# A change to a kernel

A Trainium2 kernel in raw Bass. Each change is traced through the code before it is run; then its result is given, and at the end why.

## The inputs

From the reference program:

~~~python
kernel_name = 'mk_adaln_ffn_d2_seqx_r4_a8d78d'
~~~

The reference program's inputs, by name, type and shape:

~~~text
x: float32 [8, 512, 256]
itok_B_0_3: int32 [8]
itok_B_0_8: int32 [8]
L0_cond_lora_A: float32 [4, 16, 256]
L0_cond_lora_B: float32 [4, 256, 16]
L0_cond_lang_embed: float32 [4, 256]
L0_ffn_clip_x: float32 [1]
L0_ffn_clip_down: float32 [1]
L0_ffn_w_gate: float32 [704, 256]
L0_ffn_w_up: float32 [704, 256]
L0_ffn_w_down: float32 [256, 704]
L1_cond_W1: float32 [10, 256, 64]
L1_cond_b1: float32 [10, 64]
L1_cond_W2: float32 [10, 64, 256]
L1_cond_b2: float32 [10, 256]
L1_cond_gamma: float32 [10, 256]
L1_cond_beta: float32 [10, 256]
L1_ffn_Wr: float32 [256, 9]
L1_ffn_Wg: float32 [9, 256, 704]
L1_ffn_Wu: float32 [9, 256, 704]
L1_ffn_Wd: float32 [9, 704, 256]
~~~

## The kernel

This version passes the check below. Parts that the changes do not touch are left out, as marked.

~~~python
from contextlib import ExitStack
import concourse.bass as bass
from concourse import mybir
P = 128
T = 4096
H = 256
I = 704
NB = 8
E = 9
REG = T + P
TILES = T * 2 // P + E - 1
DUMMY = E * REG
ROWS = DUMMY + P
PAY = 260
EW = 4 * I + 6 * H
MAGIC = 12582912.0
ALU = mybir.AluOpType
ACT = mybir.ActivationFunctionType
F32 = mybir.dt.float32
BF16 = mybir.dt.bfloat16
I32 = mybir.dt.int32
F16 = mybir.dt.float16
AX = mybir.AxisListType.X
AXY = mybir.AxisListType.XY
RMAX = bass.bass_isa.ReduceOp.max
CW = [P] * 5 + [I - 5 * P]
PW = [2 * I, 2 * I, 6 * H]
EXPO = 0x7F800000
SLOT = 6 * H
class Queues:
    def __init__(self, nc, ctx):
        self.nc, self.ctx = nc, ctx
        self.lists = {k: [] for k in ("pe", "act", "dve", "pool", "sp")}
        self.sems, self.count = {}, {}
        self.seen = {k: {} for k in self.lists}
    def wait(self, eng, marks):
        for name, value in marks:
            if self.seen[eng].get(name, 0) < value:
                self.seen[eng][name] = value
                s = self.sems[name]
                self.lists[eng].append(lambda e, s=s, v=value: e.wait_ge(s, v))
    def put(self, eng, name, waits, build, by=1):
        self.wait(eng, [w for w in waits if w is not None])
        if name is None:
            self.lists[eng].append(build)
            return None
        if name not in self.sems:
            self.sems[name] = self.ctx.enter_context(self.nc.semaphore("s_" + name))
            self.count[name] = 0
        self.count[name] += by
        s = self.sems[name]
        self.lists[eng].append(lambda e: build(e).then_inc(s, by))
        return (name, self.count[name])
    def dma(self, eng, name, waits, build):
        return self.put(eng, name, waits, build, 16)
def build_program(nc, x, xT, id0, id1, loraA, loraB, emb, clips, wg, wu, wd, W1, b1, W2, b2, gam, bet,
                  Wr, Wg, Wu, Wd, out):
    ctx = ExitStack()
    with ctx:
        q = Queues(nc, ctx)
        put, dma = q.put, q.dma
        Ws = nc.dram_tensor("halves", (E, P, EW), F32, kind="Internal").ap()
        Xs = nc.dram_tensor("rows", (ROWS, PAY), F32, kind="Internal").ap()
        big = ctx.enter_context(nc.sbuf_tensor("big", [P, E * EW], F32))
        small = ctx.enter_context(nc.sbuf_tensor("small", [P, 14000], F32))
        ps = ctx.enter_context(nc.psum_tensor("ps", [P, 8, 512], F32))
# ... lines 67 to 86 left out
        ident = carve(small, a, [P])
        onesf = carve(small, a, [P])
        identb = carve(small, a, [P], BF16)
# ... lines 90 to 92 left out
        RB = carve(small, a, [E])
# ... lines 94 to 101 left out
        ids = carve(small, a, [16], I32)
# ... lines 103 to 105 left out
        swg = carve(small, a, [3, 6])
        rwg = carve(small, a, [3, 6])
        cs = carve(small, a, [2, 6])
        mx = carve(small, a, [NB])
        hmx = carve(small, a, [NB])
        SD = carve(small, a, [H])
        wdT = carve(small, a, [6, H], BF16)
        WrS = carve(small, a, [2, E])
        padT = carve(small, a, [PAY])
# ... lines 115 to 120 left out
        xin = carve(small, a, [2, 2, 512])
        AT = carve(small, a, [NB, 32])
        BT = carve(small, a, [NB, H])
        embS = carve(small, a, [NB, 2])
        tT = carve(small, a, [2, 512])
        xq = carve(small, a, [2, 1024], BF16)
        wgT = carve(small, a, [2, 6 * P], BF16)
        wuT = carve(small, a, [2, 6 * P], BF16)
        sgb = carve(small, a, [4, 512])
        ub = carve(small, a, [2, 512])
        dg = carve(small, a, [P])
# ... lines 132 to 150 left out
        nm = carve(small, a, [2, 2])
# ... lines 152 to 162 left out
        OH = carve(small, a, [2, 36], BF16)
# ... lines 164 to 166 left out
        GE = carve(small, a, [TILES, E])
        GA = carve(small, a, [TILES, E])
# ... lines 169 to 171 left out
        U = [carve(small, a, [TILES]) for _ in range(3)]
# ... lines 173 to 181 left out
        yw = [carve(small, a, [H]) for _ in range(3)]
        wt = [carve(small, a, [4]) for _ in range(4)]
        xc = [carve(small, a, [5]) for _ in range(6)]
        hc = [carve(small, a, [4]) for _ in range(4)]
        identh = carve(small, a, [P], F16)
        assert a[0] <= 14000, a
        hB = bigf[:, 0:8 * 3072].rearrange("p (b c n) -> p b c n", b=8, c=6)
        cT = bigf[:, 8 * 3072:8 * 3072 + 8192].rearrange("p (b c) -> p b c", b=8)
        stage = bigf[:, 8 * EW:8 * EW + 4352]
        stg = stage[:, 0:1536].rearrange("p (c n) -> p c n", c=6)
        stu = stage[:, 1536:3072].rearrange("p (c n) -> p c n", c=6)
        std = bigf[:, 32768:32768 + 1408].rearrange("p (c n) -> p c n", c=2)
        qg = stage[:, 3072:3072 + 768].bitcast(BF16).rearrange("p (c n) -> p c n", c=6)
        qd = stage[:, 0:704].bitcast(BF16).rearrange("p (c n) -> p c n", c=2)
        k0 = put("pool", "const", [], lambda e: e.memset(ident, 0.0))
        put("pool", "const", [], lambda e: e.memset(tri, 0.0))
        put("pool", "const", [], lambda e: e.memset(onesb, 1.0))
        put("pool", "const", [], lambda e: e.memset(onesf, 1.0))
        put("pool", "const", [], lambda e: e.memset(mhalf, -0.5))
        k0 = put("pool", "const", [], lambda e: e.memset(padT, 0.0))
        put("pool", "const", [k0], lambda e: e.affine_select(out=ident, in_=ident, compare_op=ALU.not_equal,
            fill=1.0, base=0, pattern=[[-1, P]], channel_multiplier=1))
        put("pool", "const", [], lambda e: e.affine_select(out=tri, in_=tri, compare_op=ALU.is_ge,
            fill=1.0, base=0, pattern=[[-1, P]], channel_multiplier=1))
        put("pool", "const", [], lambda e: e.iota(D4, [[0, 4], [-1, E]], base=E, channel_multiplier=0,
            allow_small_or_imprecise_dtypes=True))
        put("pool", "const", [], lambda e: e.iota(RB, [[REG, E]], base=0, channel_multiplier=0,
            allow_small_or_imprecise_dtypes=True))
        put("pool", "const", [], lambda e: e.iota(base, [[REG, E]], base=0, channel_multiplier=0,
            allow_small_or_imprecise_dtypes=True))
        put("pool", "const", [], lambda e: e.iota(io72, [[1, TILES]], base=0, channel_multiplier=0,
            allow_small_or_imprecise_dtypes=True))
        put("pool", "const", [], lambda e: e.iota(pcol, [[0, 1]], base=0, channel_multiplier=1,
            allow_small_or_imprecise_dtypes=True))
        k0 = put("pool", "const", [k0], lambda e: e.iota(padT[:, 259:260].bitcast(I32), [[0, 1]], base=T,
                 channel_multiplier=1))
        kid = put("pool", "const", [k0], lambda e: e.tensor_copy(identb, ident))
        for z in (wgT, wuT):
            kz = put("dve", "edge", [], lambda e, z=z: e.memset(z[:, :, I:6 * P], 0.0))
        put("dve", "edge", [], lambda e: e.memset(stg[64:128, 5, :], 1.0))
        kedge = put("dve", "edge", [], lambda e: e.memset(stu[64:128, 5, :], 1.0))
        pieces = [(e_, j) for e_ in (4, 5, 6, 7, 8, 0, 1, 2, 3) for j in range(3)]
        EARLY = 12
        hl, stored = {}, {}
        def slot_in(n):
            o = n * SLOT if n < EARLY else 8 * 3072 + ((n - EARLY) % 3) * SLOT
            return bigf[:, o:o + PW[pieces[n][1]]]
        def col(v, n):
            c = 3 * pieces[n][0] + pieces[n][1]
            return v[:, c:c + 1]
        def halves_out(n):
            e_, j = pieces[n]
            w = PW[j] // 2
            if n < EARLY:
                o = (EARLY + n % 4) * SLOT
                hi, lo = bigf[:, o:o + w], bigf[:, o + w:o + 2 * w]
            else:
                o = e_ * EW + j * I
                hi, lo = bigf[:, o:o + w], bigf[:, o + EW // 2:o + EW // 2 + w]
            return hi.bitcast(F16), lo.bitcast(F16)
        def half_load(n, waits):
            e_, j = pieces[n]
            v, nm = slot_in(n), f"hl{n % 6}"
            waits = [*waits, hl.get(("hi", n - 6)), hl.get(("lo", n - 6))]
            if j < 2:
                hl["in", n] = dma("sp", nm, waits, lambda e: e.dma_start(v, (Wg, Wu)[j][e_]))
            else:
                v3 = v.rearrange("p (c n) -> p c n", c=6)
                dma("sp", nm, waits, lambda e: e.dma_start(v3[:, 0:5, :], Wd[e_, 0:640].rearrange("(c p) n -> p c n", p=P)))
                for r in range(2):
                    hl["in", n] = dma("sp", nm, [], lambda e, r=r: e.dma_start(v3[64 * r:64 * r + 64, 5, :], Wd[e_, 640:704]))
        def half_sum(n, waits):
            v = slot_in(n)
            w = PW[pieces[n][1]]
            o = 7 * EW - 768
            junk = halves_out(n)[0] if n < EARLY else bigf[:, o:o + w // 2].bitcast(F16)
            m = put("act", "hsum", [hl["in", n], stored.get(n - 4) if n < EARLY else hl["sum", n - 1], *waits], lambda e: e.activation(
                junk, v, ACT.Abs, accum_out=col(wsum, n)))
            hl["sum", n] = m
            m = put("pool", "htop", [m], lambda e: e.partition_all_reduce(col(wtop, n), col(wsum, n), P, RMAX))
            hl["top", n] = m
        def pow2(name, waits, top, un, scl):
            m = put("dve", name, waits, lambda e: e.tensor_scalar(un.bitcast(I32), top.bitcast(I32), EXPO, None, ALU.bitwise_and))
            m = put("dve", name, [m], lambda e: e.tensor_scalar(un, un, 2.0 ** -100, 2.0 ** -14, ALU.max, ALU.mult))
            return put("dve", name, [m], lambda e: e.reciprocal(scl, un))
        def half_scale(n):
            hl["sc", n] = pow2("hsc", [hl["top", n]], col(wtop, n), col(wun, n), col(wsc, n))
        def half_hi(n, waits=()):
            hl["hi", n] = put("act", "hhi", [hl["sc", n], *waits], lambda e: e.activation(
                halves_out(n)[0], slot_in(n), ACT.Copy, scale=col(wsc, n)))
        def half_lo(n):
            e_, j = pieces[n]
            w = PW[j]
            hi, lo = halves_out(n)
            hl["lo", n] = m = put("dve", "hlo", [hl["hi", n]], lambda e: e.scalar_tensor_tensor(
                lo, slot_in(n), col(wsc, n), hi, ALU.mult, ALU.subtract))
            if j == 2:
                hl["lo", n] = m = put("dve", "hlo", [m], lambda e: e.tensor_copy(lo[64:128, 5 * H:6 * H], hi[64:128, 5 * H:6 * H]))
            if n >= EARLY:
                return
            o = (EARLY + n % 4) * SLOT
            ov = bigf[:, o:o + w].rearrange("p (a n) -> p a n", a=2)
            dv = Ws[e_].rearrange("p (a n) -> p a n", a=2)[:, :, j * I:j * I + w // 2]
            stored[n] = dma("sp", f"hst{n % 4}", [m], lambda e: e.dma_start(dv, ov))
        dma("sp", "ids", [], lambda e: e.dma_start(ids[0:1, 0:8], id0))
        lid = dma("sp", "ids", [], lambda e: e.dma_start(ids[0:1, 8:16], id1))
        def load_w(name, dst, src):
            dma("sp", name, [], lambda e: e.dma_start(dst[:, 0:5, :], src[0:640].rearrange("(c p) h -> p c h", p=P)))
            return dma("sp", name, [], lambda e: e.dma_start(dst[0:64, 5, :], src[640:704]))
        lg = load_w("wg", stg, wg)
        lu = load_w("wu", stu, wu)
        lx = []
        cdone = [None] * NB
        tdone = [None] * NB
        def load_x(b, waits):
            lx.append(dma("sp", f"xin{b % 2}", waits, lambda e: e.dma_start(
                xin[:, b % 2], xT[:, :, 512 * b:512 * b + 512].rearrange("c p n -> p c n"))))
        load_x(0, [])
        load_x(1, [])
        ld = dma("sp", "wd", [], lambda e: e.dma_start(std, wd.rearrange("(c p) i -> p c i", p=P)))
        dma("sp", "clip", [], lambda e: e.dma_start(cl[:, 0:1], clips[0].partition_broadcast(P)))
        lcl = dma("sp", "clip", [], lambda e: e.dma_start(cl[:, 1:2], clips[1].partition_broadcast(P)))
        for n in range(3):
            half_load(n, [])
        lp = []
        for b in range(NB):
            def three(e, b=b):
                v = e.value_load(ids[0:1, b:b + 1], min_val=0, max_val=3)
                s = q.sems["lora"]
                e.dma_start(AT[:, b:b + 1, :], loraA[bass.ds(v, 1)].rearrange("a p k -> p a k")).then_inc(s, 16)
                e.dma_start(BT[0:16, b:b + 1, :], loraB[bass.ds(v, 1)].rearrange("a r d -> r a d")).then_inc(s, 16)
                return e.dma_start(embS[:, b:b + 1, :], emb[bass.ds(v, 1)].rearrange("a p k -> p a k"))
            if "lora" not in q.sems:
                q.sems["lora"] = ctx.enter_context(nc.semaphore("s_lora"))
                q.count["lora"] = 0
            q.count["lora"] += 32
            m = dma("sp", "lora", [lid], three)
            lp.append(m)
        lora = lp[-1]
        for n in range(3, 6):
            half_load(n, [])
        lwr = dma("sp", "wr", [], lambda e: e.dma_start(WrS, Wr))
        lpad = dma("sp", "pad", [k0], lambda e: e.dma_start(out[T:T + P, :], padT[:, 0:H]))
        lpad = dma("sp", "pad", [k0], lambda e: e.dma_start(Xs[DUMMY:DUMMY + P, :], padT))
        def quant_w(j, st, n, qb, landed, free):
            m = put("dve", "wq", [landed, kedge], lambda e: e.tensor_reduce(swg[:, j, 0:n], st, AX, ALU.max,
                                                                            apply_absolute_value=True))
            m = put("dve", "wq", [m], lambda e: e.tensor_scalar(swg[:, j, 0:n], swg[:, j, 0:n], 1.0 / 127.0,
                                                                None, ALU.mult))
            m = put("dve", "wq", [m], lambda e: e.reciprocal(rwg[:, j, 0:n], swg[:, j, 0:n]))
            for c in range(n):
                k = put("dve", "wq", [m], lambda e, c=c: e.tensor_scalar(st[:, c, :], st[:, c, :], rwg[:, j, c:c + 1],
                                                                         MAGIC, ALU.mult, ALU.add))
            k = put("dve", "wq", [k], lambda e: e.tensor_scalar(st, st, MAGIC + 127.0, MAGIC - 128.0, ALU.min, ALU.max))
            return put("dve", "wq", [k, free], lambda e: e.tensor_scalar(qb, st, MAGIC, None, ALU.subtract))
        psb = [ps[:, 6 + k, :].bitcast(BF16) for k in range(2)]
        ev = None
        turned = None
        for j, (st, landed, dst) in enumerate(((stg, lg, wgT), (stu, lu, wuT))):
            kq = quant_w(j, st, 6, qg, landed, turned)
            if j == 0:
                for n in range(3):
                    half_sum(n, [])
            else:
                for n in range(3):
                    half_scale(n)
                for n in range(2):
                    half_hi(n)
            for k in range(2):
                for c in range(6):
                    w = CW[c]
                    turned = put("pe", "wt", [kq, kid, ev], lambda e, k=k, c=c, w=w: e.transpose(
                        psb[k][:, P * c:P * c + w], qg[0:w, c, P * k:P * k + P], identb[0:w, 0:w]))
            for k in range(2):
                ev = put("act", "wev", [turned], lambda e, k=k, dst=dst: e.activation(dst[:, k, 0:I], psb[k][:, 0:I], ACT.Copy))
        kq = quant_w(2, std, 2, qd, ld, turned)
        for k in range(2):
            for c in range(6):
                w = CW[c]
                turned = put("pe", "wt", [kq, ev], lambda e, k=k, c=c, w=w: e.transpose(
                    psb[k][0:w, P * c:P * c + P], qd[:, k, P * c:P * c + w], identb))
        for k in range(2):
            ev = put("act", "wev", [turned], lambda e, k=k: e.activation(
                wdT[:, 0:5, P * k:P * k + P], psb[k][:, 0:640].rearrange("p (c n) -> p c n", c=5), ACT.Copy))
            ev = put("act", "wev", [turned], lambda e, k=k: e.activation(
                wdT[0:64, 5, P * k:P * k + P], psb[k][0:64, 640:768], ACT.Copy))
        kd = None
        for k in range(2):
            kd = put("dve", "dg", [kq, kid, kd], lambda e, k=k: e.tensor_scalar(dg, ident, swg[:, 2, k:k + 1], None, ALU.mult))
            kd = put("pe", "dgp", [kd, ev], lambda e, k=k: e.matmul(ps[:, 6, P * k:P * k + P], onesf, dg, start=True, stop=True))
        ksd = put("dve", "dg", [kd], lambda e: e.tensor_copy(SD, ps[:, 6, 0:H]))
        ksig = put("act", "sig", [lcl], lambda e: e.activation(sig, cl, ACT.Sigmoid))
        pt, pc = {}, {}
        for i in range(NB + 2):
            if i == 0:
                half_hi(2)
                for n in range(3):
                    half_lo(n)
            n = i + 3
            if n - 1 >= 3 and n - 1 < EARLY:
                half_hi(n - 1)
            if n < EARLY:
                half_sum(n, [])
                half_scale(n)
            if n - 1 >= 3 and n - 1 < EARLY:
                half_lo(n - 1)
            for n in ((6, 7, 8) if i == 0 else (n + 5,)):
                if n < EARLY:
                    half_load(n, [])
            if i < NB:
                b = i
                for k in range(2):
                    pt[b] = put("pe", "pt", [lx[b], lora, tdone[b - 2] if b >= 2 else None],
                                lambda e, b=b, k=k: e.matmul(ps[0:16, b % 2, :], AT[:, b, 16 * k:16 * k + 16],
                                                             xin[:, b % 2, k, :], start=(k == 0), stop=(k == 1)))
                tdone[b] = put("dve", "tT", [pt[b], pc.get(b - 2)],
                               lambda e, b=b: e.tensor_copy(tT[0:16, b % 2, :], ps[0:16, b % 2, :]))
                if b + 2 < NB:
                    load_x(b + 2, [pt[b]])
            if 1 <= i <= NB:
                b = i - 1
                for k in range(2):
                    pc[b] = put("pe", "pc", [tdone[b], cdone[b - 2] if b >= 2 else None],
                                lambda e, b=b, k=k: e.matmul(ps[:, 2 + 2 * (b % 2) + k, :],
                                                             BT[0:16, b, P * k:P * k + P], tT[0:16, b % 2, :],
                                                             start=True, stop=True))
                for k in range(2):
                    cdone[b] = put("act", "cT", [pc[b]], lambda e, b=b, k=k: e.activation(
                        cT[:, b, 512 * k:512 * k + 512], ps[:, 2 + 2 * (b % 2) + k, :], ACT.Identity,
                        bias=embS[:, b, k:k + 1]))
                kmx = put("dve", "mx", [cdone[b]], lambda e, b=b: e.tensor_reduce(
                    mx[:, b:b + 1], cT[:, b, :], AX, ALU.max, apply_absolute_value=True))
        def scale(col, parts, mark, n):
            m = put("dve", "sc", [mark], lambda e: e.tensor_reduce(sc[:, col:col + 1], parts, AX, ALU.max))
            m = put("pool", "par", [m], lambda e: e.partition_all_reduce(sc[:, col + 1:col + 2], sc[:, col:col + 1], P, RMAX))
            m = put("dve", "sc", [m, ksig], lambda e: e.tensor_scalar(sc[:, col:col + 1], sc[:, col + 1:col + 2],
                                                                    sig[:, n:n + 1], 1.0 / 127.0, ALU.mult, ALU.mult))
            return put("dve", "sc", [m], lambda e: e.reciprocal(sc[:, col + 1:col + 2], sc[:, col:col + 1]))
        halved = [stored[n] for n in range(EARLY - 4, EARLY)] + [hl["lo", EARLY - 1]]
        kx = scale(0, mx, kmx, 0)
        for j in range(2):
            kcs = put("dve", "cs", [kx], lambda e, j=j: e.tensor_scalar(cs[:, j, :], swg[:, j, :], sc[:, 0:1], None, ALU.mult))
        S = 16
        first_done = [pc[NB - 1], tdone[NB - 1], cdone[NB - 1]]
        tk = {}
        def mk(kind, s):
            return tk[kind, s] if s >= 0 else None
        def load_l1(b):
            def params(e):
                v = e.value_load(ids[0:1, 8 + b:9 + b], min_val=0, max_val=9)
                r, s_ = b % 3, q.sems[f"par{b % 3}"]
                e.dma_start(W1S[:, r:r + 1, :], W1[bass.ds(v, 1)].rearrange("a p k -> p a k")).then_inc(s_, 16)
                e.dma_start(b1S[0:64, r:r + 1, :], b1[bass.ds(v, 1)].rearrange("a p k -> p a k")).then_inc(s_, 16)
                e.dma_start(W2S[0:64, r:r + 1, :], W2[bass.ds(v, 1)].rearrange("a p k -> p a k")).then_inc(s_, 16)
                e.dma_start(W2S[64:65, r, :], b2[bass.ds(v, 1)]).then_inc(s_, 16)
                e.dma_start(gS[:, r, :], gam[bass.ds(v, 1)].partition_broadcast(P)).then_inc(s_, 16)
                return e.dma_start(bS[:, r, :], bet[bass.ds(v, 1)].partition_broadcast(P))
            name = f"par{b % 3}"
            if name not in q.sems:
                q.sems[name] = ctx.enter_context(nc.semaphore("s_" + name))
                q.count[name] = 0
            q.count[name] += 80
            tk["par", b] = dma("sp", name, [*(first_done if b < 3 else []), mk("beta", 2 * b - 5)], params)
        def load_xk(s):
            tk["xk", s] = dma("sp", f"xk{s % 2}", [*(first_done if s < 2 else []), mk("x1", s - 2)], lambda e: e.dma_start(
                xk[:, s % 2, :].rearrange("p (t n) -> p t n", t=2),
                x[256 * s:256 * s + 256, :].rearrange("(t p) n -> p t n", p=P)))
# ... lines 449 to 451 left out
        for s in range(2):
            load_xk(s)
        xqd, gu_use = {}, {}
        sil, prod, freeu = {}, {}, {}
        def quant_x(b):
            m = put("act", "xm", [kx, cdone[b]], lambda e: e.activation(cT[:, b, :], cT[:, b, :], ACT.Copy, bias=MAGIC,
                                                                       scale=sc[:, 1:2]))
            m = put("dve", "xq", [m, gu_use.get(b - 2)], lambda e: e.tensor_scalar(
                xq[:, b % 2, :], cT[:, b, :], MAGIC + 127.0, MAGIC, ALU.min, ALU.subtract))
            xqd[b] = put("dve", "xq", [m], lambda e: e.tensor_scalar(xq[:, b % 2, :], xq[:, b % 2, :], -128.0, None,
                                                                     ALU.max))
        quant_x(0)
        n = 0
        for b in range(NB):
            for c in range(6):
                w, s = P, n % 4
                first = [kz, *halved, cdone[NB - 1], ev, ksd, tdone[NB - 1], xqd[b]]
                for j, wT in enumerate((wgT, wuT)):
                    for k in range(2):
                        m = put("pe", "gu", [*first, (sil if j == 0 else freeu).get(n - 4)],
                                lambda e, j=j, k=k, wT=wT, w=w, s=s, b=b, c=c: e.matmul(
                                    ps[0:w, 4 * j + s, :], wT[:, k, P * c:P * c + w],
                                    xq[:, b % 2, 512 * k:512 * k + 512], start=(k == 0), stop=(k == 1)))
                gu_use[b] = m
                sil[n] = put("act", "sil", [m, kcs, prod.get(n - 4)], lambda e, w=w, s=s, c=c: e.activation(
                    sgb[0:w, s, :], ps[0:w, s, :], ACT.Silu, scale=cs[0:w, 0, c:c + 1]))
                if c in (0, 2, 4):
                    freeu[n] = k = put("act", "ub", [m, kcs, prod.get(n - 4)], lambda e, s=s, c=c, n_=n // 2: e.activation(
                        ub[:, n_ % 2, :], ps[:, 4 + s, :], ACT.Copy, scale=cs[:, 1, c:c + 1]))
                    prod[n] = put("pool", "prodp", [k, sil[n]], lambda e, s=s, c=c, b=b, n_=n // 2: e.tensor_tensor(
                        hB[:, b, c, :], ub[:, n_ % 2, :], sgb[:, s, :], ALU.mult))
                    pooled = prod[n]
                else:
                    freeu[n] = prod[n] = put("dve", "prod", [sil[n], m, kedge], lambda e, w=w, s=s, c=c, b=b: e.scalar_tensor_tensor(
                        hB[0:w, b, c, :], ps[0:w, 4 + s, :], cs[0:w, 1, c:c + 1], sgb[0:w, s, :], ALU.mult, ALU.mult))
                n += 1
                if c == 1 and b + 1 < NB:
                    quant_x(b + 1)
            khm = put("dve", "hmx", [prod[n - 1], pooled], lambda e, b=b: e.tensor_reduce(hmx[:, b:b + 1], hB[:, b], AXY, ALU.max,
                                                                                 apply_absolute_value=True))
        kh = scale(2, hmx, khm, 1)
        ksd = put("dve", "dg", [kh, ksd], lambda e: e.tensor_scalar(SD, SD, sc[:, 2:3], None, ALU.mult))
        l0 = [kh, gu_use[NB - 1], sil[n - 1]]
        wload = []
        def load_expert(e_, a, z, waits):
            at_ = pieces.index((e_, 0))
            wload.append(dma("sp", f"ew{len(wload)}", [*waits, *(stored[at_ + j] for j in range(3))],
                             lambda e: e.dma_start(bigf[:, e_ * EW + a:e_ * EW + z], Ws[e_][:, a:z])))
        def zone_free(n):
            e_, j = pieces[n]
            return None if e_ == 8 else mk("hq", 2 * ((e_ * EW + EW // 2 + j * I + PW[j] // 2 - 1) // 3072) + 1)
        def st_hy(s):
            v = hB[:, s // 2, :, 256 * (s % 2):256 * (s % 2) + 256]
            tk["hy", s] = put("act", "hy", [kh], lambda e: e.activation(v, v, ACT.Copy, bias=MAGIC, scale=sc[:, 3:4]))
        def st_hq(s):
            v = hB[:, s // 2, :, 256 * (s % 2):256 * (s % 2) + 256]
            m = put("dve", "hq", [mk("hy", s), mk("pd", s - 2), *l0], lambda e: e.tensor_scalar(
                hq[:, s % 2], v, MAGIC + 127.0, MAGIC, ALU.min, ALU.subtract))
            tk["hq", s] = put("dve", "hq", [m], lambda e: e.tensor_scalar(
                hq[:, s % 2], hq[:, s % 2], -128.0, None, ALU.max))
        def st_down(s):
            for t in range(2):
                for c in range(6):
                    w = CW[c]
                    tk["pd", s] = put("pe", "pd", [*l0, mk("hq", s), mk("x1", s - 2)], lambda e, t=t, c=c, w=w: e.matmul(
                        ps[:, s % 2, 256 * t:256 * t + 256], hq[0:w, s % 2, c, P * t:P * t + P], wdT[0:w, c, :],
                        start=(c == 0), stop=(c == 5)))
        def st_x1(s):
            v = x1[:, s % 3, :]
            m = put("dve", "x1", [mk("pd", s), ksd, mk("y", s - 3), mk("xst", s - 3)], lambda e: e.tensor_tensor(
                v.rearrange("p (t n) -> p t n", t=2), ps[:, s % 2, :].rearrange("p (t n) -> p t n", t=2),
                SD.rearrange("p (a n) -> p a n", a=1).to_broadcast([P, 2, H]), ALU.mult))
            tk["x1", s] = put("dve", "x1", [m, mk("xk", s)], lambda e: e.tensor_tensor(v, v, xk[:, s % 2, :], ALU.add))
        def st_xst(s):
            v = x1[:, s % 3, :]
            tk["xst", s] = dma("sp", f"xst{s % 3}", [tk["x1", s]], lambda e: e.dma_start(
                out[256 * s:256 * s + 256, :].rearrange("(t p) n -> p t n", p=P), v.rearrange("p (t n) -> p t n", t=2)))
        def st_px(s):
            for t in range(2):
                for k in range(2):
                    m = put("pe", "px", [tk["x1", s], mk("x1T", s - 1)], lambda e, t=t, k=k: e.transpose(
                        ps[:, 2, 256 * k + P * t:256 * k + P * t + P], x1[:, s % 3, 256 * t + P * k:256 * t + P * k + P], ident))
            tk["px", s] = m
        def st_x1T(s):
            tk["x1T", s] = put("act", "x1T", [mk("px", s), mk("hd", s - 2)], lambda e: e.activation(x1T[:, s % 2, :], ps[:, 2, :], ACT.Copy))
        def st_hd(s):
            b = s // 2
            for k in range(2):
                tk["hd", s] = put("pe", "hd", [mk("x1T", s), mk("par", b), mk("relu", s - 1)], lambda e, k=k: e.matmul(
                    ps[0:64, 3, 0:256], W1S[:, b % 3, 64 * k:64 * k + 64], x1T[:, s % 2, 256 * k:256 * k + 256],
                    start=(k == 0), stop=(k == 1)))
        def st_relu(s):
            b = s // 2
            tk["relu", s] = put("act", "relu", [tk["hd", s], mk("par", b), mk("ad", s - 2)], lambda e: e.activation(
                hT1[0:64, s % 2, :], ps[0:64, 3, 0:256], ACT.Relu, bias=b1S[0:64, b % 3, :]))
        def st_ad(s):
            b = s // 2
            for t in range(2):
                tk["ad", s] = put("pe", "ad", [tk["relu", s], kone, mk("par", b), mk("y", s - 1)], lambda e, t=t: e.matmul(
                    ps[:, 4, 256 * t:256 * t + 256], hT1[0:65, s % 2, P * t:P * t + P], W2S[0:65, b % 3, :],
                    start=True, stop=True))
        def st_ln(s):
            r = s % 2
# ... lines 555 to 566 left out
        def st_nrm(s):
            r = s % 2
            for t in range(2):
                tk["nrm", s] = put("act", "nrm", [mk("rstd", s)], lambda e, t=t: e.activation(
                    yb[:, r, 256 * t:256 * t + 256], yb[:, r, 256 * t:256 * t + 256], ACT.Identity,
                    bias=nb[:, r, t:t + 1], scale=rstd[:, r, t:t + 1]))
# ... lines 573 to 591 left out
        def st_lnT(s):
            tk["lnT", s] = put("act", "lnT", [mk("pl", s), mk("lg", s - 2)], lambda e: e.activation(lnT[:, s % 2, :], ps[:, 5, :], ACT.Copy))
# ... lines 594 to 601 left out
        def bc(v):
            return v.rearrange("p (t a) -> p t a", a=1).to_broadcast([P, 4, E])
        def tt(name, waits, o, i0, i1, op):
            return put("dve", name, waits, lambda e: e.tensor_tensor(o, i0, i1, op))
        def red(name, waits, o, i0, op):
            return put("dve", name, waits, lambda e: e.tensor_reduce(o, i0, AX, op))
        oh1, oh2 = [ohF[:, 36 * k:36 * k + 36].rearrange("p (t n) -> p t n", t=4) for k in range(2)]
        dl, ex = [v[:, 0:36].rearrange("p (t n) -> p t n", t=4) for v in (dlF, exF)]
        posIf = [v.rearrange("p k t -> p (k t)") for v in posI]
        def st_L(b):
            lv = ps[:, 6, 0:64].rearrange("p (t n) -> p t n", t=4)[:, :, 0:E]
            tk["L", b] = put("dve", "rt", [tk["lg", 2 * b + 1], mk("route", b - 1), mk("ex", b - 1)], lambda e:
                             e.tensor_copy(Lg, lv))
# ... lines 615 to 658 left out
        def st_scatter(b, half):
            for t in range(2 * half, 2 * half + 2):
                for k in range(2):
                    tk["sc", b] = dma("pool", f"sc{b % 3}", [tk["route", b], tk["beta", 2 * b + 1]], lambda e, t=t, k=k:
                        e.indirect_dma_start(out=Xs[:, :], out_offset=bass.IndirectOffsetOnAxis(
                            ap=posI[b % 3][:, k, t:t + 1], axis=0), in_=pay[b % 3][:, t, :], in_offset=None))
        for i in range(S + 8):
            def at(lag, f):
                if 0 <= i - lag < S:
                    f(i - lag)
            def piece(lag, f, *more):
                if 0 <= i - lag < 27 - EARLY:
                    f(EARLY + i - lag, *more)
# ... lines 672 to 725 left out
        e72, r72, _ = t72
# ... lines 727 to 747 left out
            def padded(e, e_=e_):
                v = e.value_load(baseI[0:1, e_:e_ + 1], min_val=0, max_val=DUMMY - P)
                return e.dma_start(Xs[bass.ds(v, P), :], padT)
# ... lines 751 to 762 left out
        def load_rows(t):
            def rows(e):
                v = e.value_load(rowI[0:1, t:t + 1], min_val=0, max_val=DUMMY)
                return e.dma_start(xs[t % 9], Xs[bass.ds(v, P), :])
            tk["xs", t] = dma("sp", f"xs{t % 9}", [tab, *rows_ready, mk("add", t - 9)], rows)
        def x_bound(t):
            tk["xa", t] = put("act", "xa", [mk("xs", t), mk("xp", t - 3), mk("xc", t - 6)], lambda e: e.activation(
                xh[t % 3][:, 0, :], xs[t % 9][:, 0:H], ACT.Abs, accum_out=xc[t % 6][:, 0:1]))
        def x_scale(t):
            c = xc[t % 6]
            tk["xsc", t] = pow2("xsc", [mk("xa", t), mk("sg", t - 6), mk("hid", t - 6)], c[:, 0:1], c[:, 1:2], c[:, 2:3])
            put("dve", "xc", [tk["xsc", t], mg], lambda e: e.tensor_scalar(c[:, 3:4], c[:, 1:2], U[0][:, t:t + 1], None, ALU.mult))
            tk["xc", t] = put("dve", "xc", [], lambda e: e.tensor_scalar(c[:, 4:5], c[:, 1:2], U[1][:, t:t + 1], None, ALU.mult))
        def x_hi(t):
            tk["xhi", t] = put("act", "xhi", [mk("xsc", t)], lambda e: e.activation(
                xh[t % 3][:, 0, :], xs[t % 9][:, 0:H], ACT.Copy, scale=xc[t % 6][:, 2:3]))
        def x_lo(t):
            tk["xlo", t] = put("dve", "xlo", [mk("xhi", t), mk("xp", t - 3)], lambda e: e.scalar_tensor_tensor(
                xh[t % 3][:, 1, :], xs[t % 9][:, 0:H], xc[t % 6][:, 2:3], xh[t % 3][:, 0, :], ALU.mult, ALU.subtract))
        psx = ps[:, 6, :].bitcast(F16)
        psh = psf[:, 2048:3072].bitcast(F16)
        def turn_rows(t):
            for k in range(4):
                tk["xp", t] = put("pe", "xp", [mk("xlo", t), mk("xhi", t), kidh, mk("xsT", t - 1)], lambda e, k=k: e.transpose(
                    psx[:, P * k:P * k + P], xh[t % 3][:, k // 2, P * (k % 2):P * (k % 2) + P], identh))
        def evac_rows(t):
            tk["xsT", t] = put("dve", "xsT", [mk("xp", t), mk("up", t - 2)], lambda e: e.tensor_copy(
                xsT[t % 2], psx[:, 0:4 * P].rearrange("p (k n) -> p k n", k=4)))
        off = {}
        def proj(t, j, free):
            def first(e):
                off[t] = e.value_load(offI[0:1, t:t + 1], min_val=0, max_val=(E - 1) * 2 * EW)
            if j == 0:
# ... lines 796 to 802 left out
        def silu(t):
            tk["sg", t] = put("act", "sg", [tk["gate", t], mk("xc", t), mk("hid", t - 2)], lambda e: e.activation(
                sgE[t % 2].rearrange("p (a n) -> p a n", a=2), ps[:, 0:2, 0:352], ACT.Silu, scale=xc[t % 6][:, 3:4]))
        def times(t):
            tk["hid", t] = put("dve", "hid", [mk("sg", t), mk("up", t), mk("hhi", t - 2), mk("hlo", t - 2)],
                               lambda e: e.scalar_tensor_tensor(
                hid[t % 2].rearrange("p (a n) -> p a n", a=2), ps[:, 2:4, 0:352], xc[t % 6][:, 4:5],
                sgE[t % 2].rearrange("p (a n) -> p a n", a=2), ALU.mult, ALU.mult))
        def h_bound(t):
            tk["ha", t] = put("act", "ha", [mk("hid", t), mk("hp", t - 2), mk("yw", t - 4)], lambda e: e.activation(
                hh[t % 2][:, 0:I], hid[t % 2], ACT.Abs, accum_out=hc[t % 4][:, 0:1]))
        def h_scale(t):
            c = hc[t % 4]
            tk["hsc2", t] = pow2("hsc2", [mk("ha", t), mk("yw", t - 4)], c[:, 0:1], c[:, 1:2], c[:, 2:3])
        def h_hi(t):
            tk["hhi", t] = put("act", "hhi2", [mk("hsc2", t)], lambda e: e.activation(
                hh[t % 2][:, 0:I], hid[t % 2], ACT.Copy, scale=hc[t % 4][:, 2:3]))
        def h_lo(t):
            for o, a_, b_ in ((I, 5 * P, I), (6 * P, 0, 5 * P)):
                tk["hlo", t] = put("dve", "hlo2", [mk("hhi", t), mk("hp", t - 2)], lambda e, o=o, a_=a_, b_=b_: e.scalar_tensor_tensor(
                    hh[t % 2][:, o:o + b_ - a_], hid[t % 2][:, a_:b_], hc[t % 4][:, 2:3], hh[t % 2][:, a_:b_],
                    ALU.mult, ALU.subtract))
        def turn_hid(t):
            for c in range(11):
                tk["hp", t] = put("pe", "hp", [mk("hhi", t), mk("hlo", t), mk("hTa", t - 1), mk("hTb", t - 1)], lambda e, c=c: e.transpose(
                    psh[:, P * c:P * c + P], hh[t % 2][:, P * c:P * c + P], identh))
        def evac_hid_a(t):
            tk["hTa", t] = put("act", "hTa", [mk("hp", t), mk("dn", t - 2), mg], lambda e: e.activation(
                hTE[t % 2][:, 0:8, :], psh[:, 0:1024].rearrange("p (c n) -> p c n", c=8), ACT.Copy))
        def evac_hid_b(t):
            tk["hTb", t] = put("dve", "hTb", [mk("hp", t), mk("dn", t - 2), mg], lambda e: e.tensor_copy(
                hTE[t % 2][:, 8:11, :], psh[:, 1024:1408].rearrange("p (c n) -> p c n", c=3)))
        def down(t):
            terms = [(P, 5, 1, 5)] + [(P, *x) for c in range(5) for x in ((c, 0, c), (c, 1, c), (6 + c, 0, c))] + [(64, 5, 0, 5)]
            for n, (w, hc_, wp, c) in enumerate(terms):
                tk["dn", t] = put("pe", "dn", [mk("hTa", t), mk("hTb", t), mk("yw", t - 1)], lambda e, n=n, w=w, hc_=hc_, wp=wp, c=c: e.matmul(
                    ps[:, 7, 0:H], hTE[t % 2][0:w, hc_, :], bigh[0:w, bass.ds(off[t] + wp * EW + 4 * I + H * c, H)],
                    start=(n == 0), stop=(n == len(terms) - 1)))
# ... lines 841 to 864 left out
        for t in range(TILES + 2):
            def on(lag, f):
                if 0 <= t - lag < TILES:
                    f(t - lag)
# ... lines 869 to 888 left out
            on(-5, load_rows)
        q.wait("sp", [tk["add", TILES - 1], *out_ready])
        block = ctx.enter_context(nc.Block())
        @block.sync
        def _(e):
            for f in q.lists["sp"]:
                f(e)
        @block.tensor
        def _(e):
            for f in q.lists["pe"]:
                f(e)
        @block.scalar
        def _(e):
            for f in q.lists["act"]:
                f(e)
        @block.vector
        def _(e):
            for f in q.lists["dve"]:
                f(e)
        @block.gpsimd
        def _(e):
            for f in q.lists["pool"]:
                f(e)
def kernel(x, itok_B_0_3, itok_B_0_8, L0_cond_lora_A, L0_cond_lora_B, L0_cond_lang_embed, L0_ffn_clip_x,
# ... lines 913 to 918 left out
    def split(a, k):
        a = np.asarray(a)
        lead, n = a.shape[:-2], a.shape[-1]
        a = a.reshape(*lead, k, 128, n)
        return np.ascontiguousarray(np.swapaxes(a, -3, -2)).reshape(*lead, 128, k * n)
# ... lines 924 to 950 left out
    for name, a in ins.items():
        a = np.ascontiguousarray(a)
        arrays["in_" + name] = a
        aps[name] = nc.dram_tensor("in_" + name, a.shape, mb.dt.from_np(a.dtype), kind="ExternalInput").ap()
    out = nc.dram_tensor("out_0", (4096 + 128, 256), mb.dt.float32, kind="ExternalOutput").ap()
# ... lines 956 to 960 left out
~~~

## The check

Each version is built for the chip and then run in the instruction-level simulator with its race detector on. The run must end, and the outputs must be finite and agree with the reference within bounds. A version can fail by a data race, a semaphore race, a deadlock, NaN or inf, wrong values, a read of memory that it has not written, or a refusal by the build. The simulator fills memory that was never written with NaN and refuses most reads of bytes that still belong to an earlier tile.

## Change 1, to the kernel above

~~~diff
--- before.py
+++ after.py
@@ -241,8 +241,7 @@
             return hi.bitcast(F16), lo.bitcast(F16)
         def half_load(n, waits):
             e_, j = pieces[n]
-            v, nm = slot_in(n), f"hl{n % 6}"
-            waits = [*waits, hl.get(("hi", n - 6)), hl.get(("lo", n - 6))]
+            v, nm = slot_in(n), f"hl{n if n < EARLY else n % 6}"
             if j < 2:
                 hl["in", n] = dma("sp", nm, waits, lambda e: e.dma_start(v, (Wg, Wu)[j][e_]))
             else:
@@ -288,41 +287,32 @@
         def load_w(name, dst, src):
             dma("sp", name, [], lambda e: e.dma_start(dst[:, 0:5, :], src[0:640].rearrange("(c p) h -> p c h", p=P)))
             return dma("sp", name, [], lambda e: e.dma_start(dst[0:64, 5, :], src[640:704]))
-        lg = load_w("wg", stg, wg)
-        lu = load_w("wu", stu, wu)
         lx = []
         cdone = [None] * NB
         tdone = [None] * NB
         def load_x(b, waits):
             lx.append(dma("sp", f"xin{b % 2}", waits, lambda e: e.dma_start(
                 xin[:, b % 2], xT[:, :, 512 * b:512 * b + 512].rearrange("c p n -> p c n"))))
+        lora = []
+        for b in range(NB):
+            def three(e, b=b):
+                v = e.value_load(ids[0:1, b:b + 1], min_val=0, max_val=3)
+                s = q.sems[f"lora{b}"]
+                e.dma_start(AT[:, b:b + 1, :], loraA[bass.ds(v, 1)].rearrange("a p k -> p a k")).then_inc(s, 16)
+                e.dma_start(BT[0:16, b:b + 1, :], loraB[bass.ds(v, 1)].rearrange("a r d -> r a d")).then_inc(s, 16)
+                return e.dma_start(embS[:, b:b + 1, :], emb[bass.ds(v, 1)].rearrange("a p k -> p a k"))
+            q.sems[f"lora{b}"] = ctx.enter_context(nc.semaphore(f"s_lora{b}"))
+            q.count[f"lora{b}"] = 32
+            lora.append(dma("act", f"lora{b}", [lid], three))
         load_x(0, [])
+        lg = load_w("wg", stg, wg)
         load_x(1, [])
+        lu = load_w("wu", stu, wu)
         ld = dma("sp", "wd", [], lambda e: e.dma_start(std, wd.rearrange("(c p) i -> p c i", p=P)))
         dma("sp", "clip", [], lambda e: e.dma_start(cl[:, 0:1], clips[0].partition_broadcast(P)))
         lcl = dma("sp", "clip", [], lambda e: e.dma_start(cl[:, 1:2], clips[1].partition_broadcast(P)))
-        for n in range(3):
+        for n in range(4):
             half_load(n, [])
-        lp = []
-        for b in range(NB):
-            def three(e, b=b):
-                v = e.value_load(ids[0:1, b:b + 1], min_val=0, max_val=3)
-                s = q.sems["lora"]
-                e.dma_start(AT[:, b:b + 1, :], loraA[bass.ds(v, 1)].rearrange("a p k -> p a k")).then_inc(s, 16)
-                e.dma_start(BT[0:16, b:b + 1, :], loraB[bass.ds(v, 1)].rearrange("a r d -> r a d")).then_inc(s, 16)
-                return e.dma_start(embS[:, b:b + 1, :], emb[bass.ds(v, 1)].rearrange("a p k -> p a k"))
-            if "lora" not in q.sems:
-                q.sems["lora"] = ctx.enter_context(nc.semaphore("s_lora"))
-                q.count["lora"] = 0
-            q.count["lora"] += 32
-            m = dma("sp", "lora", [lid], three)
-            lp.append(m)
-        lora = lp[-1]
-        for n in range(3, 6):
-            half_load(n, [])
-        lwr = dma("sp", "wr", [], lambda e: e.dma_start(WrS, Wr))
-        lpad = dma("sp", "pad", [k0], lambda e: e.dma_start(out[T:T + P, :], padT[:, 0:H]))
-        lpad = dma("sp", "pad", [k0], lambda e: e.dma_start(Xs[DUMMY:DUMMY + P, :], padT))
         def quant_w(j, st, n, qb, landed, free):
             m = put("dve", "wq", [landed, kedge], lambda e: e.tensor_reduce(swg[:, j, 0:n], st, AX, ALU.max,
                                                                             apply_absolute_value=True))
@@ -335,89 +325,99 @@
             k = put("dve", "wq", [k], lambda e: e.tensor_scalar(st, st, MAGIC + 127.0, MAGIC - 128.0, ALU.min, ALU.max))
             return put("dve", "wq", [k, free], lambda e: e.tensor_scalar(qb, st, MAGIC, None, ALU.subtract))
         psb = [ps[:, 6 + k, :].bitcast(BF16) for k in range(2)]
-        ev = None
-        turned = None
-        for j, (st, landed, dst) in enumerate(((stg, lg, wgT), (stu, lu, wuT))):
-            kq = quant_w(j, st, 6, qg, landed, turned)
-            if j == 0:
-                for n in range(3):
-                    half_sum(n, [])
-            else:
-                for n in range(3):
-                    half_scale(n)
-                for n in range(2):
-                    half_hi(n)
+        ev = {}
+        turned = {}
+        kq = {}
+        def quant(j):
+            st, landed = ((stg, lg), (stu, lu), (std, ld))[j]
+            kq[j] = quant_w(j, st, (6, 6, 2)[j], qd if j == 2 else qg, landed, turned.get(j - 1))
+        def turn(j):
             for k in range(2):
                 for c in range(6):
                     w = CW[c]
-                    turned = put("pe", "wt", [kq, kid, ev], lambda e, k=k, c=c, w=w: e.transpose(
-                        psb[k][:, P * c:P * c + w], qg[0:w, c, P * k:P * k + P], identb[0:w, 0:w]))
+                    if j < 2:
+                        o, i_, d = psb[k][:, P * c:P * c + w], qg[0:w, c, P * k:P * k + P], identb[0:w, 0:w]
+                    else:
+                        o, i_, d = psb[k][0:w, P * c:P * c + P], qd[:, k, P * c:P * c + w], identb
+                    turned[j] = put("pe", "wt", [kq[j], kid, ev.get(j - 1)], lambda e, o=o, i_=i_, d=d: e.transpose(o, i_, d))
             for k in range(2):
-                ev = put("act", "wev", [turned], lambda e, k=k, dst=dst: e.activation(dst[:, k, 0:I], psb[k][:, 0:I], ACT.Copy))
-        kq = quant_w(2, std, 2, qd, ld, turned)
-        for k in range(2):
-            for c in range(6):
-                w = CW[c]
-                turned = put("pe", "wt", [kq, ev], lambda e, k=k, c=c, w=w: e.transpose(
-                    psb[k][0:w, P * c:P * c + P], qd[:, k, P * c:P * c + w], identb))
-        for k in range(2):
-            ev = put("act", "wev", [turned], lambda e, k=k: e.activation(
-                wdT[:, 0:5, P * k:P * k + P], psb[k][:, 0:640].rearrange("p (c n) -> p c n", c=5), ACT.Copy))
-            ev = put("act", "wev", [turned], lambda e, k=k: e.activation(
-                wdT[0:64, 5, P * k:P * k + P], psb[k][0:64, 640:768], ACT.Copy))
+                if j < 2:
+                    dst = (wgT, wuT)[j]
+                    ev[j] = put("act", "wev", [turned[j]], lambda e, k=k, dst=dst: e.activation(dst[:, k, 0:I], psb[k][:, 0:I], ACT.Copy))
+                else:
+                    put("act", "wev", [turned[j]], lambda e, k=k: e.activation(
+                        wdT[:, 0:5, P * k:P * k + P], psb[k][:, 0:640].rearrange("p (c n) -> p c n", c=5), ACT.Copy))
+                    ev[j] = put("act", "wev", [], lambda e, k=k: e.activation(
+                        wdT[0:64, 5, P * k:P * k + P], psb[k][0:64, 640:768], ACT.Copy))
+        pt, pc = {}, {}
+        def project(b):
+            for k in range(2):
+                pt[b] = put("pe", "pt", [lx[b], lora[b], tdone[b - 2] if b >= 2 else None],
+                            lambda e, b=b, k=k: e.matmul(ps[0:16, b % 2, :], AT[:, b, 16 * k:16 * k + 16],
+                                                         xin[:, b % 2, k, :], start=(k == 0), stop=(k == 1)))
+            tdone[b] = put("act", "tT", [pt[b], pc.get(b - 2)],
+                           lambda e, b=b: e.activation(tT[0:16, b % 2, :], ps[0:16, b % 2, :], ACT.Copy))
+            if b + 2 < NB:
+                load_x(b + 2, [pt[b]])
+        def expand(b):
+            for k in range(2):
+                pc[b] = put("pe", "pc", [tdone[b], lora[b], cdone[b - 2] if b >= 2 else None],
+                            lambda e, b=b, k=k: e.matmul(ps[:, 2 + 2 * (b % 2) + k, :],
+                                                         BT[0:16, b, P * k:P * k + P], tT[0:16, b % 2, :],
+                                                         start=True, stop=True))
+            for k in range(2):
+                cdone[b] = put("act", "cT", [pc[b], lora[b]], lambda e, b=b, k=k: e.activation(
+                    cT[:, b, 512 * k:512 * k + 512], ps[:, 2 + 2 * (b % 2) + k, :], ACT.Identity,
+                    bias=embS[:, b, k:k + 1]))
+            return put("dve", "mx", [cdone[b]], lambda e, b=b: e.tensor_reduce(
+                mx[:, b:b + 1], cT[:, b, :], AX, ALU.max, apply_absolute_value=True))
+        project(0)
+        quant(0)
+        project(1)
+        turn(0)
+        quant(1)
+        kmx = expand(0)
+        begun = []
+        order = iter(range(EARLY))
+        for i in range(2, NB + 2):
+            if i < NB:
+                project(i)
+            if i < 8:
+                for n in (2 * i, 2 * i + 1):
+                    if n < EARLY:
+                        half_load(n, [])
+            for n in begun:
+                half_hi(n)
+            kmx = expand(i - 1) if i <= NB else kmx
+            for n in begun:
+                half_lo(n)
+            begun = [n for _, n in zip(range(1 if i == 2 else 2), order)]
+            if i == 3:
+                quant(2)
+            for n in begun:
+                half_sum(n, [])
+            for n in begun:
+                half_scale(n)
+            if i <= 3:
+                turn(i - 1)
+            if i == 4:
+                lwr = dma("sp", "wr", [], lambda e: e.dma_start(WrS, Wr))
+                lpad = dma("sp", "pad", [k0], lambda e: e.dma_start(out[T:T + P, :], padT[:, 0:H]))
+                lpad = dma("sp", "pad", [k0], lambda e: e.dma_start(Xs[DUMMY:DUMMY + P, :], padT))
+        ev = ev[2]
         kd = None
         for k in range(2):
-            kd = put("dve", "dg", [kq, kid, kd], lambda e, k=k: e.tensor_scalar(dg, ident, swg[:, 2, k:k + 1], None, ALU.mult))
+            kd = put("dve", "dg", [kq[2], kid, kd], lambda e, k=k: e.tensor_scalar(dg, ident, swg[:, 2, k:k + 1], None, ALU.mult))
             kd = put("pe", "dgp", [kd, ev], lambda e, k=k: e.matmul(ps[:, 6, P * k:P * k + P], onesf, dg, start=True, stop=True))
         ksd = put("dve", "dg", [kd], lambda e: e.tensor_copy(SD, ps[:, 6, 0:H]))
         ksig = put("act", "sig", [lcl], lambda e: e.activation(sig, cl, ACT.Sigmoid))
-        pt, pc = {}, {}
-        for i in range(NB + 2):
-            if i == 0:
-                half_hi(2)
-                for n in range(3):
-                    half_lo(n)
-            n = i + 3
-            if n - 1 >= 3 and n - 1 < EARLY:
-                half_hi(n - 1)
-            if n < EARLY:
-                half_sum(n, [])
-                half_scale(n)
-            if n - 1 >= 3 and n - 1 < EARLY:
-                half_lo(n - 1)
-            for n in ((6, 7, 8) if i == 0 else (n + 5,)):
-                if n < EARLY:
-                    half_load(n, [])
-            if i < NB:
-                b = i
-                for k in range(2):
-                    pt[b] = put("pe", "pt", [lx[b], lora, tdone[b - 2] if b >= 2 else None],
-                                lambda e, b=b, k=k: e.matmul(ps[0:16, b % 2, :], AT[:, b, 16 * k:16 * k + 16],
-                                                             xin[:, b % 2, k, :], start=(k == 0), stop=(k == 1)))
-                tdone[b] = put("dve", "tT", [pt[b], pc.get(b - 2)],
-                               lambda e, b=b: e.tensor_copy(tT[0:16, b % 2, :], ps[0:16, b % 2, :]))
-                if b + 2 < NB:
-                    load_x(b + 2, [pt[b]])
-            if 1 <= i <= NB:
-                b = i - 1
-                for k in range(2):
-                    pc[b] = put("pe", "pc", [tdone[b], cdone[b - 2] if b >= 2 else None],
-                                lambda e, b=b, k=k: e.matmul(ps[:, 2 + 2 * (b % 2) + k, :],
-                                                             BT[0:16, b, P * k:P * k + P], tT[0:16, b % 2, :],
-                                                             start=True, stop=True))
-                for k in range(2):
-                    cdone[b] = put("act", "cT", [pc[b]], lambda e, b=b, k=k: e.activation(
-                        cT[:, b, 512 * k:512 * k + 512], ps[:, 2 + 2 * (b % 2) + k, :], ACT.Identity,
-                        bias=embS[:, b, k:k + 1]))
-                kmx = put("dve", "mx", [cdone[b]], lambda e, b=b: e.tensor_reduce(
-                    mx[:, b:b + 1], cT[:, b, :], AX, ALU.max, apply_absolute_value=True))
         def scale(col, parts, mark, n):
             m = put("dve", "sc", [mark], lambda e: e.tensor_reduce(sc[:, col:col + 1], parts, AX, ALU.max))
             m = put("pool", "par", [m], lambda e: e.partition_all_reduce(sc[:, col + 1:col + 2], sc[:, col:col + 1], P, RMAX))
             m = put("dve", "sc", [m, ksig], lambda e: e.tensor_scalar(sc[:, col:col + 1], sc[:, col + 1:col + 2],
                                                                     sig[:, n:n + 1], 1.0 / 127.0, ALU.mult, ALU.mult))
             return put("dve", "sc", [m], lambda e: e.reciprocal(sc[:, col + 1:col + 2], sc[:, col:col + 1]))
-        halved = [stored[n] for n in range(EARLY - 4, EARLY)] + [hl["lo", EARLY - 1]]
+        halved = [[hl["lo", 2 * b], hl["lo", 2 * b + 1]] if b < 6 else [stored[2 * b - 4], stored[2 * b - 3]] for b in range(NB)]
         kx = scale(0, mx, kmx, 0)
         for j in range(2):
             kcs = put("dve", "cs", [kx], lambda e, j=j: e.tensor_scalar(cs[:, j, :], swg[:, j, :], sc[:, 0:1], None, ALU.mult))
@@ -465,7 +465,7 @@
         for b in range(NB):
             for c in range(6):
                 w, s = P, n % 4
-                first = [kz, *halved, cdone[NB - 1], ev, ksd, tdone[NB - 1], xqd[b]]
+                first = [kz, cdone[NB - 1], ev, ksd, tdone[NB - 1], xqd[b]]
                 for j, wT in enumerate((wgT, wuT)):
                     for k in range(2):
                         m = put("pe", "gu", [*first, (sil if j == 0 else freeu).get(n - 4)],
@@ -478,11 +478,11 @@
                 if c in (0, 2, 4):
                     freeu[n] = k = put("act", "ub", [m, kcs, prod.get(n - 4)], lambda e, s=s, c=c, n_=n // 2: e.activation(
                         ub[:, n_ % 2, :], ps[:, 4 + s, :], ACT.Copy, scale=cs[:, 1, c:c + 1]))
-                    prod[n] = put("pool", "prodp", [k, sil[n]], lambda e, s=s, c=c, b=b, n_=n // 2: e.tensor_tensor(
+                    prod[n] = put("pool", "prodp", [k, sil[n], *halved[b]], lambda e, s=s, c=c, b=b, n_=n // 2: e.tensor_tensor(
                         hB[:, b, c, :], ub[:, n_ % 2, :], sgb[:, s, :], ALU.mult))
                     pooled = prod[n]
                 else:
-                    freeu[n] = prod[n] = put("dve", "prod", [sil[n], m, kedge], lambda e, w=w, s=s, c=c, b=b: e.scalar_tensor_tensor(
+                    freeu[n] = prod[n] = put("dve", "prod", [sil[n], m, kedge, *halved[b]], lambda e, w=w, s=s, c=c, b=b: e.scalar_tensor_tensor(
                         hB[0:w, b, c, :], ps[0:w, 4 + s, :], cs[0:w, 1, c:c + 1], sgb[0:w, s, :], ALU.mult, ALU.mult))
                 n += 1
                 if c == 1 and b + 1 < NB:
~~~

### Trace

1. The hunks, in order.
- `half_load`: semaphores become hl0..hl11 for n<12, then `n % 6`. The waits on hi/lo of n-6 are removed.
- Loads: the lora DMAs move from SP to ACT, with one semaphore per b. wg/wu are interleaved with x loads, and four half loads come first. wr and pad move later.
- Prologue: it is split into `quant`, `turn`, `project`, `expand`. tT is evacuated by ACT instead of DVE. Banks are 0/1 (pt), 2..5 (pc), 6/7 (wt).
- Loop i=2..9: it paces the 12 early pieces with `begun`.
- `halved` becomes a list per b. It is dropped from the "gu" matmuls and added to both hB writers.

2. Early load addresses. `slot_in(n)` is n*1536 for n<12, so 0..18432, all distinct. Output slots are (12+n%4)*1536, so 18432..24576. cT is 24576..32768, std is 32768..34176, and stage starts at 34816. No early load reuses a slot, so the removed hi/lo waits protected no bytes for n<12.

3. Late loads (n>=12). The slot is `(n - EARLY) % 3`. n=15 reuses the slot of n=12, while the old built-in wait was on piece 9. That wait never covered distance 3, so the cover comes from the caller, whose call is left out. The first late loads need cT free; hi/lo of 6 never gave that either.

4. Could hl0 now be met by two increments? It is used by n=0, 12, 18, 24, all j=0 and 16 each. ACT waits for 16 in `half_sum(0)`. n=12 overwrites cT, whose last readers are the xq instructions. A load that respects them follows kx, hence kmx on DVE. The mx of expand(7) sits in DVE order after `half_lo(7)` and earlier, and lo(0) followed ACT's wait. hl2 carries 48 for each j=2 piece, and the recorded mark is the third DMA. For n=18 against n=12, the slot cover on piece 15 puts ACT past its wait for 12. The visible part closes; the exact late waits are unseen.

5. Piece schedule. Loads: 0..3 first, i=2: 4,5; i=3: 6,7; i=4: 8,9; i=5: 10,11; i=6 none. `zip(range(..), order)` pulls the range first, so no piece is lost. begun: i=2: 0; i=3: 1,2; i=4: 3,4; i=5: 5,6; i=6: 7,8; i=7: 9,10; i=8: 11; i=9: empty. hi/lo(11) run at i=9. All twelve get in, sum, top, hi, lo and stored, and every load is put before its sum.

6. Does `stored.get(n - 4)` silently return None? sum(4) is at i=4 and stored[0] is made at i=3. Sums 5,6 at i=5 need stored 1,2, made at i=4. Sums 7,8 at i=6 need 3,4, made at i=5. Sums 9,10 at i=7 need 5,6, made at i=6. Sum 11 at i=8 needs 7, made at i=7. All exist, so junk and hi writes follow the store of the slot, and lo follows hi.

7. hB reuse, the riskiest part. hB[b] covers 3072b..3072b+3072, which is slots 2b and 2b+1. For b=0: lo 0 and lo 1. For b=5: lo 10 and lo 11. lo follows hi, which follows sum and the load; for j=2 the mark is the later tensor_copy. For b=6 the slots are 12,13, last used by n=8,9, and 2b-4=8, 2b-3=9. For b=7: n=10,11. Pool waits by `[k, sil[n], *halved[b]]`, DVE by `[sil[n], m, kedge, *halved[b]]`. Both writers are covered for every b. The gu matmul writes only PSUM and reads wgT/wuT/xq, so its lost wait touches nothing in hB. kh later depends on both writers.

8. PSUM banks 0/1 and tT. project(b) waits for tdone[b-2]; tdone[b] waits for pc[b-2]. At i=2, pc[0] exists from `expand(0)`; at i=3, pc[1] exists from i=2; at i=7, pc[5] from i=6. ACT reads one of the banks only after `pt[b]`. expand(b) waits for `tdone[b]`, lora[b] and cdone[b-2] for banks 2..5. expand runs for 0 and then 1..7 at i=2..8; at i=9 kmx is kept. An ACT fp32 Copy from PSUM to SBUF is a legal evacuation.

9. Banks 6/7 and staging. The order is quant(0), turn(0), quant(1), turn(1) at i=2, quant(2) and turn(2) at i=3. quant(1)'s write of qg waits for turned[0], quant(2)'s of qd for turned[1]. turn(j) waits for ev[j-1], the last ACT read, and the semaphore count covers the earlier one. In turn(2) the second ACT read has `[]`, but ACT waited for turned[2] just before. qd takes stage 0..704, old stg bytes, which DVE last used in quant(0), followed by waits on wq. dgp in bank 6 waits for ev[2]. The first gu waits for `cdone[NB - 1], ev, ksd, tdone[NB - 1]`, covering every prologue bank.

10. Lora on ACT. `q.count` is set to 32 and `dma` makes it 48, matching three increments of 16 on a semaphore of its own. AT is read under lora[b] by "pt", BT by "pc", embS by "cT". ACT is an HWDGE issuer per the Trainium skill (DMA: Bandwidth & Descriptors), and these are plain copies without a cast, so the engine is legal.

11. SP lost its wait on lid, yet `params` does `value_load(ids[0:1, 8 + b:9 + b])` on SP. Is ids ordered? For b<3 the waits include cdone[7]. That is an ACT instruction queued after ACT's wait for ids>=32, and pc[7] depends on lora DMAs issued after that wait. So the read is ordered transitively, and later b follow in SP order. The suspicion closes on `*(first_done if b < 3 else [])`.

12. xin reuse: load_x(2) waits for pt[0] and increments xin0 only after PE has passed its wait for lx[0]. `lx` is appended in order 0,1,2,.., so lx[b] is right. first_done still covers the readers of xin, AT, BT, tT and embS.

13. Deadlock? Every wait names a mark returned by an earlier `put`, and each queue keeps put order, so the trace order itself satisfies all waits. DVE blocks on turned[0] in quant(1), but turn(0) needs only quant(0), kid and PE's project(1), whose inputs are already queued.

14. Names and limits. `ev = ev[2]` comes after the last turn call, and no delayed lambda reads the dict. `kq[2]` is used for dg. wr and pad are still issued and assigned, with k0 as before. New semaphores are six hl and seven more lora, and the printed names stay below the 256 on the core, of which some are reserved. SBUF does not grow.

15. Forecast: a pass is expected. The riskiest new access is the Pool/DVE write to hB[b], closed by `*halved[b]` with indices 2b, 2b+1 and 2b-4, 2b-3. The remaining doubt is the unseen waits handed to late `half_load` calls, where a race would show first.

Verdict before the run: it passes the check (chance of passing: 86 in 100).

### Result

The version passed the check.

## Why change 1 passed

A near version failed with a data race:

~~~text
RaceCondition: Single-core race (core 0)
WRITE(big) without proper synchronization with prior op READ(big) which is PE instruction #7, but this WRITE is only synchronized with PE instructions through #6.
Prior Instruction I-1696 :  PE Matmult wait:S[s_const]>=15 out=[dt.bfloat16@ps_set+6144:[[8192, 128], [1, 128]]] in=[dt.bfloat16@small_set+512:[[28000, 128], [1, 128]], dt.bfloat16@big_set+75776:[[78336, 128], [1, 128]]] start_tensor_calc=True stop_tensor_calc=True is_transpose=True tile_size=(128, 128) tile_position=(0, 0)  update:S[s_wt]++1
[cut]
~~~

From that version to this one:

~~~diff
--- before.py
+++ after.py
@@ -375,7 +375,7 @@
         quant(0)
         project(1)
+        turn(0)
+        quant(1)
         kmx = expand(0)
-        quant(1)
-        turn(0)
         begun = []
         order = iter(range(EARLY))
~~~

The rule comes from the code: `quant(j)` fetches its write-after-read guard when it is called, through `turned.get(j - 1)`. That mark exists only if `turn(j - 1)` was called before, and `.get` returns None silently. `quant(0)` and `quant(1)` both write the one buffer `qg`, which the transposes of `turn(0)` read on PE. Here `turn(0)` precedes `quant(1)`, so the last `tensor_scalar` into `qg` carries `[k, free]` with `free` the mark of the last transpose.

The near version called `quant(1)` first, so `free` was None and was dropped. Its message names a PE transpose reading big at bf16 offset 75776, which is 2 * (8 * 4352 + 3072), the start of `qg`. PE instruction #7 is the first transpose: `project(0)`, `project(1)` and `expand(0)` give two matmuls each. Sync through #6 fits DVE's wait on `cdone[0]` in `expand(0)`. The writer is not printed; likely it is the final `tensor_scalar` of `quant(1)`. In the kernel before the change the variable `turned` already held the previous weight's transposes when passed to `quant_w`.

With this overlap `turn(0)` could transpose values of `wu` into `wgT`, on a chip as well; that was not run.

The trace in hindsight. The forecast was right. Step 9 decided it: it lists `quant(0)`, `turn(0)`, `quant(1)` and states that the write of `qg` waits for `turned[0]`, the guard the near version lacked. Steps 6 and 7, on `stored` and `halved`, also hold on recount. Step 15 ranked the hB writes as riskiest; the near run broke at `qg` instead. Steps 3 and 4 leaned on the left-out calls of late `half_load`; the pass settles that open doubt for the simulator only.

To carry over. When inline staging code is split into helpers that fetch their guard with `turned.get(j - 1)`, check that each call comes after the call that records the mark, because a missing mark drops the wait silently.
